# A change to a kernel

A Trainium2 kernel in raw Bass. Each change is traced through the code before it is run; then its result is given, and at the end why.

## The inputs

From the reference program:

~~~python
kernel_name = 'mk_decoder_postln_d1_seqx_r8_a140e9'
~~~

The reference program's inputs, by name, type and shape:

~~~text
x: float32 [32, 100, 128]
ctx_1024: float32 [32, 1444, 128]
L0_attn_W_r: float32 [128, 128]
L0_attn_b_r: float32 [128]
L0_attn_W_k: float32 [128, 128]
L0_attn_b_k: float32 [128]
L0_attn_W_v: float32 [128, 128]
L0_attn_b_v: float32 [128]
L0_attn_W_g: float32 [128, 128]
L0_attn_b_g: float32 [128]
L0_attn_W_o: float32 [128, 128]
L0_attn_b_o: float32 [128]
L0_attn_decay: float32 [16, 1, 1]
L0_attn_eta: float32 [16, 1, 1]
L0_attn_time_mix_r: float32 [1, 1, 128]
L0_attn_time_mix_k: float32 [1, 1, 128]
L0_attn_time_mix_v: float32 [1, 1, 128]
L0_attn_time_mix_g: float32 [1, 1, 128]
L0_attn_gn_weight: float32 [128]
L0_attn_gn_bias: float32 [128]
L0_xattn_Wq: float32 [128, 128]
L0_xattn_bq: float32 [128]
L0_xattn_Wk: float32 [128, 128]
L0_xattn_bk: float32 [128]
L0_xattn_Wv: float32 [128, 128]
L0_xattn_bv: float32 [128]
L0_xattn_Wo: float32 [128, 128]
L0_xattn_bo: float32 [128]
L0_ffn_gate_w: float32 [8, 128]
L0_ffn_gate_b: float32 [8]
L0_ffn_w1: float32 [8, 128, 128]
L0_ffn_b1: float32 [8, 128]
L0_ffn_w2: float32 [8, 128, 128]
L0_ffn_b2: float32 [8, 128]
L0_ffn_w3: float32 [8, 128, 128]
L0_ffn_b3: float32 [8, 128]
~~~

## The kernel

This version passes the check below. Parts that the changes do not touch are left out, as marked.

~~~python
from contextlib import ExitStack
import concourse.bass as bass
from concourse import mybir
F32 = mybir.dt.float32
BF16 = mybir.dt.bfloat16
I32 = mybir.dt.int32
U32 = mybir.dt.uint32
ALU = mybir.AluOpType
ACT = mybir.ActivationFunctionType
AX = mybir.AxisListType
RMAX = bass.bass_isa.ReduceOp.max
B, T, C = 32, 100, 128
H, D = 16, 8
S = 1444
E = 8
G = 4
NG = B // G
GT = G * T
Q4 = 4
NQ = H // Q4
KT = (S + 127) // 128
LAST = S - (KT - 1) * 128
PAIRS = H // 2
ARENA = 42000
SLOTS = 6
K_PART = (0, 0, 0, 1, 1, 2)
Q_PART = (0, 1, 2, 0, 1, 0)
ROWS = SLOTS * 16
UNITS = 2
UC = 4 * 2 * T
KC = (482, 482, 480)
NU = KT * UNITS
SS = 3
MAXN = (D ** 0.5) * 2.0
SCORE_BOUND = 64.0
UNROLL = 4
STEPS = 6
CHORES = ((1, "k0"), (5, "k1"), (9, "k2"), (17, "bound"), (19, "sums"), (21, "attn"), (23, "out"))
SPREADS = ((11, "v0"), (12, "v1"), (13, "v2"))
NCH = len(CHORES)
CHORE = {name: i for i, (_, name) in enumerate(CHORES)}
def rows_of(t):
    return LAST if t == KT - 1 else 128
def build(nc, xT, xn, ctxT, Wrkvg, brkvg, mix, WoT, vec_c, bias_t, dec_in, eta_in,
          Wq, Wk, Wv, Wxo, gate_wT, gate_b, dec_all_in, headsel_in, w1, w2, w3, b12, b3, ident_in, iota_in, out):
    with ExitStack() as ctx:
        def sb(name, shape, dt=F32):
            return ctx.enter_context(nc.sbuf_tensor(name, shape, dt))
        def sem(name):
            return ctx.enter_context(nc.semaphore(name))
        v_d = nc.dram_tensor("v_d", (B, 128, KT * C), F32).ap()
        rkv_d = nc.dram_tensor("rkv_d", (B, T, 3 * C), F32).ap()
        wkv_d = nc.dram_tensor("wkv_d", (B, T, C), F32).ap()
        qparts_d = nc.dram_tensor("qparts_d", (3, C, B * T), BF16).ap()
        kparts_d = nc.dram_tensor("kparts_d", (2, 3, C, S), BF16).ap()
        ident = sb("ident", [128, 128])
        iota = sb("iota", [128, E])
        w_now = sb("w_now", [C, 4, C])
        w_prev = sb("w_prev", [C, 4, C])
        mix_s = sb("mix_s", [C, 4])
        mixc_s = sb("mixc_s", [C, 4])
        wo_s = sb("wo_s", [C, C])
        vecc = sb("vecc", [C, 4])
        bias_s = sb("bias_s", [T, 4, C])
        dec = sb("dec", [128, Q4])
        root_eta = sb("root_eta", [T, 2 * H])
        wq_s = sb("wq_s", [C, C])
        wk_s = sb("wk_s", [C, C])
        wv_s = sb("wv_s", [C, C])
        wxo_s = sb("wxo_s", [C, C])
        gw_s = sb("gw_s", [C, E])
        gb_s = sb("gb_s", [T, E])
        eps_s = sb("eps_s", [128, 1])
        x1 = sb("x1", [T, B + 1, C])
        dec_all = sb("dec_all", [1, 2, H])
        clip_test = sb("clip_test", [1, 4, H])
        flags = sb("flags", [1, 4], I32)
        headsel = sb("headsel", [C, H])
        qabs = sb("qabs", [C, B + 2])
        kabs = sb("kabs", [C, 2])
        kbound = sb("kbound", [C, 1])
        gate = sb("gate", [T, B, C])
        arena = sb("arena", [128, ARENA])
        def view(off, n, dt=F32, rows=128):
            v = arena[0:rows, off:off + n]
            if dt != F32:
                v = v.bitcast(dt)
            return v
        at = [0]
        def carve(n):
            o = at[0]
            at[0] += n
            assert at[0] <= ARENA, at[0]
            return o
        def per_batch(v):
            return v.rearrange("p (b n) -> p b n", b=G)
        rkv = view(carve((T + 1) * 96), (T + 1) * 96).rearrange("p (t n) -> p t n", n=96)
        over_wkv = at[0]
        wkv = view(carve((T + 1) * 32), (T + 1) * 32).rearrange("p (t n) -> p t n", n=32)
        state = [view(carve(256), 256) for _ in range(2)]
        decayed = view(carve(256), 256)
        prod = [view(carve(320), 320).rearrange("p (h i j) -> p h i j", h=4, i=D) for _ in range(2)]
        upd = view(carve(256), 256)
        rprod = view(carve(256), 256)
        small = view(carve(128), 128)
        stage2 = at[0]
        at[0] = over_wkv
        xg = [per_batch(view(carve(G * (T + 1)), G * (T + 1))) for _ in range(2)]
        gsig = per_batch(view(carve(G * C), G * C, rows=T))
        kv_sq = per_batch(view(carve(G * 2 * C), G * 2 * C, rows=T))
        nrm = per_batch(view(carve(G * 2 * H), G * 2 * H, rows=T))
        assert at[0] <= over_wkv + (T + 1) * 32
        at[0] = stage2
        kst0 = carve(PAIRS * S // 2)
        kres = view(carve(KC[0]), KC[0])
        kpart = view(carve(3 * S // 2), 3 * S // 2, dt=BF16).rearrange("p (s n) -> p s n", s=3)
        over_k = at[0]
        ctx_s = [view(carve(S), S) for _ in range(2)]
        qst = [view(carve(PAIRS * T), PAIRS * T, dt=BF16, rows=ROWS).rearrange(
            "p (h e t) -> p h e t", h=PAIRS, e=2) for _ in range(2)]
        over_vst1 = at[0] + KT * 256
        vst = [view(carve(KT * 256), KT * 256).rearrange("p (k h n) -> p k h n", k=KT, h=PAIRS) for _ in range(2)]
        over_pexp = at[0]
        pexp = [view(carve(UC), UC) for _ in range(SS)]
        vbuf = [view(carve(KT * C), KT * C) for _ in range(2)]
        over_acc = at[0]
        acc_s = view(carve(4 * T), 4 * T)
        rden = view(carve(H), H, rows=T)
        attn = view(carve(C), C, rows=T).rearrange("p (h d) -> p h d", h=H)
        attnT = view(carve(T), T)
        at[0] = kst0
        rkv_nat = [per_batch(view(carve(G * 3 * C), G * 3 * C, rows=T)) for _ in range(2)]
        nat = [per_batch(view(carve(G * 512), G * 512, rows=T)) for _ in range(2)]
        assert at[0] <= over_k
        b_rkvg = view(over_pexp, 4 * C, rows=T)
        wrkvg = view(over_acc, 4 * C).rearrange("p (w n) -> p w n", w=4)
        dk = view(over_vst1, (T + 1) * 32).rearrange("p (t n) -> p t n", n=32)
        kk = view(over_acc, T * Q4).rearrange("p (t h) -> p t h", h=Q4)
        assert over_vst1 + (T + 1) * 32 <= over_pexp + UC
        at[0] = 0
        natw = [per_batch(view(carve(G * C), G * C, rows=T)) for _ in range(2)]
        xin = [per_batch(view(carve(G * C), G * C, rows=T)) for _ in range(2)]
        osum = [per_batch(view(carve(G * C), G * C, rows=T)) for _ in range(2)]
        attT = [view(carve(GT), GT) for _ in range(2)]
        x1T = [view(carve(GT), GT) for _ in range(2)]
        qpart = [view(carve(3 * GT // 2), 3 * GT // 2, dt=BF16).rearrange("p (s n) -> p s n", s=3) for _ in range(2)]
        qres = view(carve(GT), GT)
        bst = view(carve(64), 64)
        assert at[0] <= over_wkv
        at[0] = 0
        kst = [view(o, PAIRS * S // 2, dt=BF16, rows=ROWS).rearrange("p (h n) -> p h n", h=PAIRS)
               for o in (kst0, carve(PAIRS * S // 2))]
        dif = [view(carve(UC), UC) for _ in range(2)]
        rmax = view(carve(2 * UC), 2 * UC)
        amax = view(carve(2 * UC), 2 * UC)
        wexp = [view(carve(E * C), E * C).rearrange("p (e n) -> p e n", e=E) for _ in range(3)]
        b12_s = view(carve(2 * E), 2 * E).rearrange("p (l e) -> p l e", l=2)
        b3_s = view(carve(C), C, rows=E)
        assert at[0] <= stage2
        at[0] = stage2
        x2, fin, pr, cw = ([view(carve(G * k), G * k, rows=T).rearrange("p (b n) -> p b n", b=G) for _ in range(2)]
                           for k in (C, C, E, E))
        x2T, h1, h2 = ([view(carve(GT), GT) for _ in range(2)] for _ in range(3))
        cwT = [view(carve(GT), GT, rows=E) for _ in range(2)]
        lg, top, topf, oh = (view(carve(G * E), G * E, rows=T).rearrange("p (b e) -> p b e", b=G) for _ in range(4))
        topi = view(carve(G * 8), G * 8, rows=T, dt=U32).rearrange("p (b e) -> p b e", b=G)
        sm3 = view(carve(128), 128, rows=T)
        ps = ctx.enter_context(nc.psum_tensor("ps", [128, 8, 512], F32))
        wrkvg_in = sem("wrkvg_in")
        consts_in = sem("consts_in")
        experts_in = sem("experts_in")
        mixed_w = sem("mixed_w")
        xg_zero = sem("xg_zero")
        xg_in = [sem(f"xg_in{i}") for i in range(2)]
        proj_done = sem("proj_done")
        bias_done = sem("bias_done")
        sig_done = sem("sig_done")
        gated = sem("gated")
        kv_squared = sem("kv_squared")
        norm2_ready = sem("norm2_ready")
        norm_ready = sem("norm_ready")
        rkv_ready = sem("rkv_ready")
        rkv_out = [sem(f"rkv_out{i}") for i in range(2)]
        rkv_in = sem("rkv_in")
        chain = sem("chain")
        step_ss = sem("step_ss")
        step_n = sem("step_n")
        recur = sem("recur")
        act_recur = sem("act_recur")
        rprod_ready = sem("rprod_ready")
        dk_ready = sem("dk_ready")
        vbuf_set = sem("vbuf_set")
        v_posted = sem("v_posted")
        v_copied = sem("v_copied")
        v_out = [sem(f"v_out{i}") for i in range(2)]
        v_in = [sem(f"v_in{i}") for i in range(2)]
        v_spread = sem("v_spread")
        clip_sig = sem("clip_sig")
        clip_flag = sem("clip_flag")
        wkv_ready = sem("wkv_ready")
        wkv_out = [sem(f"wkv_out{i}") for i in range(2)]
        var_ready = sem("var_ready")
        std_ready = sem("std_ready")
        natw_in = [sem(f"natw_in{i}") for i in range(2)]
        wkvT_posted = sem("wkvT_posted")
        attT_ready = sem("attT_ready")
        o_posted = sem("o_posted")
        x_added = sem("x_added")
        x1_ready = sem("x1_ready")
        x1T_posted = sem("x1T_posted")
        x1T_ready = sem("x1T_ready")
        q_posted = sem("q_posted")
        q_high = sem("q_high")
        qpart_ready = sem("qpart_ready")
        q_out = [sem(f"q_out{i}") for i in range(2)]
        ctx_in = [sem(f"ctx_in{i}") for i in range(2)]
        kpart_ready = sem("kpart_ready")
        kpart_out = [sem(f"kpart_out{i}") for i in range(3)]
        kst_in = [sem(f"kst_in{i}") for i in range(2)]
        chore_posted = sem("chore_posted")
        chore_taken = sem("chore_taken")
        score1 = sem("score1")
        score1_read = sem("score1_read")
        rmax_ready = sem("rmax_ready")
        amax_ready = sem("amax_ready")
        scored = sem("scored")
        dif_ready = sem("dif_ready")
        exp_done = sem("exp_done")
        pv_done = sem("pv_done")
        pool_set = sem("pool_set")
        vst_set = sem("vst_set")
        acc_copied = sem("acc_copied")
        kbound_ready = sem("kbound_ready")
        flag_ready = sem("flag_ready")
        x2_ready = sem("x2_ready")
# ... lines 236 to 251 left out
        PRE, POST = 0, 64
        PRO = 8
# ... lines 254 to 259 left out
        def passed(eng):
            eng.sem_inc(waits_passed, 1)
        def chained(eng, sm, base):
            n = [0]
            def link(ins):
                n[0] += 1
                ins.then_inc(sm, 1)
                eng.wait_ge(sm, base + n[0])
            return link, n
        N_STEP = 13
        @block.sync
        def _(sp):
            def load_x(g):
                sp.dma_start(xg[g % 2][:, :, 1:T + 1], xT[:, g * G:(g + 1) * G, :]).then_inc(xg_in[g % 2], 16)
            def load_ctx(b, u):
                sp.dma_start(ctx_s[u][:, :], ctxT[bass.ds(b, 1)].rearrange("o c n -> (o c) n")
                             ).then_inc(ctx_in[u], 16)
# ... lines 277 to 286 left out
            def redistribute(g):
                sp.wait_ge(rkv_out[g % 2], 16 * (g // 2) + 32)
                for q in range(NQ):
                    sp.dma_start(rkv[32 * q + g * G:32 * q + g * G + G, 0:T, :].rearrange("p t (w n) -> p t w n", w=3),
                                 rkv_d[g * G:(g + 1) * G].rearrange("b t (w q n) -> q b t w n", w=3, q=NQ)[q]
                                 ).then_inc(rkv_in, 16)
# ... lines 293 to 306 left out
            def store_k(b, u):
                o = 0
                for i, w in enumerate(KC):
                    sp.wait_ge(kpart_ready, b * 3 + i + 1)
                    passed(sp)
                    sp.dma_start(kparts_d[u, :, :, o:o + w].rearrange("s c n -> c s n"), kpart[:, :, o:o + w]
                                 ).then_inc(kpart_out[i], 16)
                    o += w
            def stack_k(b, u):
                for i in range(3):
                    sp.wait_ge(kpart_out[i], 16 * (b + 1))
                    passed(sp)
                for s in range(SLOTS):
                    sp.dma_start(kst[u][16 * s:16 * s + 16, :, :],
                                 kparts_d[u, K_PART[s]].rearrange("(h p) n -> p h n", p=16)).then_inc(kst_in[u], 16)
            def move_q(src, u):
                for s in range(SLOTS):
                    for e in range(2):
                        sp.dma_start(qst[u][16 * s + 8 * e:16 * s + 8 * e + 8, :, e, :],
                                     qparts_d[Q_PART[s], :, bass.ds(src * T, T)].rearrange(
                                         "(h e p) n -> e p h n", e=2, p=8)[e]).then_inc(kst_in[u], 16)
            def load_v(b, u):
                sp.dma_start(vbuf[u][:, :], v_d[bass.ds(b, 1)].rearrange("o p n -> (o p) n")).then_inc(v_in[u], 16)
            def v_moves(b, u, nxt):
                sp.wait_ge(v_posted, b + 1)
                passed(sp)
                load_ctx(nxt, u)
                sp.wait_ge(v_copied, b + 1 + 2)
                passed(sp)
                sp.dma_start(v_d[bass.ds(b, 1)].rearrange("o p n -> (o p) n"), vbuf[u][:, :]).then_inc(v_out[u], 16)
# ... lines 337 to 354 left out
            def load_group(g, u):
                sp.dma_start(natw[u][:, :, :], wkv_d[bass.ds(g * G, G)].rearrange("b t n -> t b n")
                             ).then_inc(natw_in[u], 16)
                sp.dma_start(xin[u][:, :, :], xn[bass.ds(g * G, G)].rearrange("b t n -> t b n")
                             ).then_inc(natw_in[u], 16)
            def store_q(g, u):
                sp.wait_ge(qpart_ready, g + 1)
                passed(sp)
                sp.dma_start(qparts_d[:, :, bass.ds(g * GT, GT)].rearrange("s c n -> c s n"),
                             qpart[u][:, :, :]).then_inc(q_out[u], 16)
            sp.wait_ge(wkv_out[0], 16 * NQ)
            load_group(0, 0)
# ... lines 367 to 371 left out
            def q_out_x_in(g, u):
                store_q(g, u)
                sp.wait_ge(x_added, g + 2)
                passed(sp)
                load_group(g + 3, 1 - u)
# ... lines 377 to 380 left out
            store_q(NG - 3, 1)
            sp.wait_ge(q_out[0], 32)
            move_q(0, 0)
            store_q(NG - 2, 0)
            store_q(NG - 1, 1)
            for u in range(2):
                sp.wait_ge(q_out[u], 16 * (NG // 2 + 1))
            for dst, src in zip(wexp, (w1, w2, w3)):
                sp.dma_start(dst[:, :, :], src.rearrange("e d o -> d e o")).then_inc(experts_in, 16)
# ... lines 390 to 426 left out
            def project_k(u, i):
                o = sum(KC[:i])
                return nc.tensor.matmul(ps[:, 7, 0:KC[i]], wk_s[:], ctx_s[u][:, o:o + KC[i]], start=True, stop=True)
            def project_v(b, u):
                pe.wait_ge(ctx_in[u], 8 * (b - u) + 16)
                pe.wait_ge(v_copied, b + 1)
                for t in range(KT):
                    m = rows_of(t)
                    last = nc.tensor.matmul(ps[0:m, 3 * u + t // 4, t % 4 * C:(t % 4 + 1) * C],
                                            ctx_s[u][:, t * 128:t * 128 + m], wv_s[:], start=True, stop=True)
                last.then_inc(v_posted, 1)
# ... lines 438 to 464 left out
            def output_projection(g, u):
                pe.wait_ge(natw_in[u], 16 * (g - u) + 32)
                for b in range(G):
                    last = nc.tensor.transpose(ps[:, u, b * T:(b + 1) * T], natw[u][:, b, :], ident[0:T, 0:T])
                last.then_inc(wkvT_posted, 1)
                pe.wait_ge(attT_ready, g + 1)
                for b in range(G):
                    last = nc.tensor.matmul(ps[0:T, 2 + u, b * C:(b + 1) * C], attT[u][:, b * T:(b + 1) * T], wo_s[:],
                                            start=True, stop=True)
                last.then_inc(o_posted, 1)
            def q_projection(g, u):
                pe.wait_ge(x1_ready, g + 1)
                for b in range(G):
                    last = nc.tensor.transpose(ps[:, 4 + u, b * T:(b + 1) * T], osum[u][:, b, :], ident[0:T, 0:T])
                last.then_inc(x1T_posted, 1)
                pe.wait_ge(x1T_ready, g + 1)
                nc.tensor.matmul(ps[:, 6 + u, 0:GT], wq_s[:], x1T[u][:, :], start=True, stop=True).then_inc(q_posted, 1)
# ... lines 482 to 489 left out
            def bound():
                return nc.tensor.matmul(ps[0:1, 7, 0:H], kbound[:], headsel[:], start=True, stop=True)
            def sums():
                for s in range(2):
                    for e in range(2):
                        last = nc.tensor.transpose(ps[0:T, 7, s * 256 + e * 112:s * 256 + e * 112 + 128],
                                                   acc_s[:, s * 200 + e * 100:s * 200 + e * 100 + 100], ident[:])
                return last
            def scores(u, n):
                t, slot = n // 2, n % SS
                m = rows_of(t)
                for j in range(4):
                    last = nc.tensor.matmul(ps[0:m, 2 * slot + j // 2, j % 2 * 200:j % 2 * 200 + 200],
                                            kst[u][:, n % 2 * 4 + j, t * 128:t * 128 + m],
                                            qst[u][:, n % 2 * 4 + j, :, :], start=True, stop=True)
                return last
            def pv(u, n, slot, t):
                m, un = rows_of(t), n % 2
                for j in range(4):
                    last = nc.tensor.matmul(ps[32 * j:32 * j + 32, 6, un * 200:un * 200 + 200],
                                            vst[u][0:m, t, un * 4 + j, :],
                                            pexp[slot][0:m, j * 200:j * 200 + 200],
                                            start=(n == 0), stop=(n >= NU - 2), skip_group_check=True)
                return last
            def pv_unit(b, u, n):
                if n == 0:
                    pe.wait_ge(acc_copied, b + 1)
                pe.wait_ge(exp_done, NU * (b + 1) + n + 1)
                if n >= NU - 2:
                    passed(pe)
                pv(u, n, n % SS, n // 2).then_inc(pv_done, 1)
# ... lines 521 to 599 left out
            def transposed(g, u):
                pe.wait_ge(x2_ready, g + 1)
                for b in range(G):
                    last = nc.tensor.transpose(ps[:, 0, b * T:(b + 1) * T], x2[u][:, b, :], ident[0:T, 0:T])
                last.then_inc(x2T_posted, 1)
            def logits(g, u):
                pe.wait_ge(x2T_ready, g + 1)
                for b in range(G):
                    last = nc.tensor.matmul(ps[0:T, 1, b * E:(b + 1) * E], x2T[u][:, b * T:(b + 1) * T], gw_s[:],
                                            start=True, stop=True)
                last.then_inc(logits_posted, 1)
# ... lines 611 to 623 left out
            def layer1(g, u, e):
                pe.wait_ge(h1_ready, g * E + e - 1 + 2)
                nc.tensor.matmul(ps[:, 2 + e % 2, 0:GT], wexp[0][:, e, :], x2T[u][:, :], start=True,
                                 stop=True).then_inc(h1_posted, 1)
            def layer2(g, u, e):
                pe.wait_ge(h1_ready, g * E + e + 1 + 2)
                nc.tensor.matmul(ps[:, 4 + e % 2, 0:GT], wexp[1][:, e, :], h1[e % 2][:, :], start=True,
                                 stop=True).then_inc(h2_posted, 1)
            def layer3(g, u, e):
                pe.wait_ge(h2_ready, g * E + e + 1)
                pe.wait_ge(h3_used, g * E + e - 1 + 2)
                for b in range(G):
                    last = nc.tensor.matmul(ps[0:T, 6 + e % 2, b * C:(b + 1) * C], h2[e % 2][:, b * T:(b + 1) * T],
                                            wexp[2][:, e, :], start=True, stop=True)
                last.then_inc(h3_posted, 1)
# ... lines 639 to 661 left out
        def _(act):
# ... lines 663 to 679 left out
            def copy_v(b, u, part):
                if part == 0:
                    act.wait_ge(v_posted, b + 1)
                    act.wait_ge(v_out[u], 8 * (b - u) + 16)
                if part < 2:
                    nc.scalar.activation(vbuf[u][:, 512 * part:512 * part + 512], ps[:, 3 * u + part, :], ACT.Copy)
                else:
                    nc.scalar.activation(vbuf[u][:, 1024:1408], ps[:, 3 * u + 2, 0:384], ACT.Copy)
                    nc.scalar.activation(vbuf[u][0:LAST, 1408:1536], ps[0:LAST, 3 * u + 2, 384:512], ACT.Copy
                                         ).then_inc(v_copied, 1)
# ... lines 690 to 702 left out
                def minus_v(t, u):
                    nc.scalar.activation(prod[u][:, :, :, D], rkv[:, bass.ds(t, 1), 64:96].rearrange(
                        "p o (h d) -> p (o h) d", d=D), ACT.Copy, scale=-1.0).then_inc(act_recur, 1)
# ... lines 706 to 710 left out
                def decay(t, u):
                    act.wait_ge(recur, t * STEPS + 1)
                    for h in range(Q4):
                        last = nc.scalar.activation(decayed[:, 64 * h:64 * h + 64],
                                                    state[u][:, 64 * h:64 * h + 64], ACT.Copy,
                                                    scale=dec[:, h:h + 1])
                    last.then_inc(act_recur, 1)
                    minus_v(t + 1, u)
# ... lines 719 to 728 left out
            def scaled_wkv(g, u):
                act.wait_ge(wkvT_posted, g + 1)
                nc.scalar.activation(attT[u][:, :], ps[:, u, 0:GT], ACT.Identity, scale=vecc[:, 0:1],
                                     bias=vecc[:, 1:2]).then_inc(attT_ready, 1)
            def x1_and_q(g, u):
                act.wait_ge(var_ready, g + 2)
                nc.scalar.activation(bst[0:T, 40:44], bst[0:T, 32:40].rearrange("p (h n) -> p h n", n=2)[:, :, 1],
                                     ACT.Sqrt, bias=eps_s[0:T]).then_inc(std_ready, 1)
                act.wait_ge(x1T_posted, g + 1)
                nc.scalar.activation(x1T[u][:, :], ps[:, 4 + u, 0:GT], ACT.Copy).then_inc(x1T_ready, 1)
                act.wait_ge(q_posted, g + 1)
                act.wait_ge(q_out[u], 8 * (g - u) + 16)
                nc.scalar.activation(qpart[u][:, 0, :], ps[:, 6 + u, 0:GT], ACT.Identity, bias=vecc[:, 2:3]
                                     ).then_inc(q_high, 1)
# ... lines 743 to 772 left out
            def std(o):
                nc.scalar.activation(sm3[:, o + 40:o + 44],
                                     sm3[:, o + 32:o + 40].rearrange("p (h n) -> p h n", n=2)[:, :, 1],
                                     ACT.Sqrt, bias=eps_s[0:T]).then_inc(std3, 1)
            def gate_exps(g, u):
                act.wait_ge(logits_ready, g + 1)
                nc.scalar.activation(pr[u][:, :, :], lg[:, :, :], ACT.Exp).then_inc(gate_exp, 1)
# ... lines 780 to 817 left out
            def clear_v(u, done):
                nc.gpsimd.memset(vst[u][:, :, :, :], 0.0).then_inc(pool_set, 1)
                pool.wait_ge(pool_set, done + 1)
                for e in range(2):
                    nc.gpsimd.memset(vst[u][:, :, :, 16 * e + D:16 * e + D + 1], 1.0).then_inc(pool_set, 1)
                pool.wait_ge(pool_set, done + 3)
                pool.sem_inc(vst_set, 1)
# ... lines 825 to 841 left out
            def maxima(b, u):
                pool.wait_ge(flag_ready, b + 1)
                passed(pool)
                flag = pool.value_load(flags[0:1, 1 + u:2 + u], min_val=0, max_val=1)
                with pool.If(flag):
                    pool.wait_ge(rmax_ready, b + 1)
                    passed(pool)
                    nc.gpsimd.partition_all_reduce(amax[:, :], rmax[:, :], 128, RMAX).then_inc(amax_ready, 1)
                    pool.wait_ge(amax_ready, b + 2)
                    passed(pool)
                with pool.Else():
                    pool.sem_inc(amax_ready, 1)
# ... lines 854 to 857 left out
        def _(dve):
            V = nc.vector
            for freed in (proj_done, bias_done, bias_done, gated, v_copied, v_copied):
                dve.sem_inc(freed, 1)
            for stored in (*rkv_out, *v_out, *q_out, *out_stored):
                dve.sem_inc(stored, 16)
            for freed in (pv_done, amax_ready, rprod_ready):
# ... lines 865 to 885 left out
            def add_bias(g, u):
                dve.wait_ge(proj_done, g + 2)
                V.tensor_tensor(nat[u][:, :, :], ps[0:T, 4 * u:4 * u + 4, :],
                                b_rkvg.unsqueeze(1).broadcast_to([T, G, 512]), ALU.add).then_inc(bias_done, 1)
# ... lines 890 to 949 left out
            def k_max(u, base):
                V.tensor_reduce(kabs[:, u:u + 1], kpart[:, 0, :], AX.X, ALU.max, apply_absolute_value=True
                                ).then_inc(chain, 1)
                dve.wait_ge(chain, base + 3 * n_k + 1)
            def bound_scores(b, u):
                V.tensor_tensor(kbound[:], kabs[:, u:u + 1], qabs[:, bass.ds(b, 1)], ALU.mult
                                ).then_inc(kbound_ready, 1)
            def spread_v(b, u, i):
                dve.wait_ge(v_in[u], 8 * (b - u) + 16)
                if not isinstance(b, int):
                    dve.wait_ge(pv_done, NU * (b - 1) + 4)
                dst = vst[u].rearrange("p k h (e n) -> p (k h e) n", e=2)
                src = vbuf[u][:, :].rearrange("p (k n) -> p k n", n=D)
                if i < 2:
                    V.tensor_copy(dst[:, 64 * i:64 * i + 64, 0:D], src[:, 64 * i:64 * i + 64, :])
                else:
                    V.tensor_copy(dst[:, 128:176, 0:D], src[:, 128:176, :])
                    V.tensor_copy(dst[0:LAST, 176:192, 0:D], src[0:LAST, 176:192, :]).then_inc(v_spread, 1)
# ... lines 968 to 971 left out
            def vec_of(tile, t, o):
                return tile[:, bass.ds(t, 1), o:o + 32].rearrange("p o (h d) -> p (o h) d", d=D)
            def over_i(v):
                return v.unsqueeze(2).broadcast_to([128, 4, D, D])
            def over_j(v):
                return v.unsqueeze(3).broadcast_to([128, 4, D, D])
            def head(v):
                return v.unsqueeze(2).broadcast_to([128, 4, D * D])
            st4 = [x.rearrange("p (h i j) -> p h i j", h=4, i=D) for x in state]
            sth = state[0].rearrange("p (h n) -> p h n", h=4)
            up4 = upd.rearrange("p (h i j) -> p h i j", h=4, i=D)
            pred = small[:, 16:48].rearrange("p (h i) -> p h i", h=4)
            dve.sem_inc(recur, 1)
            dve.wait_ge(clip_flag, 1)
            may_clip = dve.value_load(flags[0:1, 0:1], min_val=0, max_val=1)
            with dve.If(may_clip):
                dve.sem_inc(chain, 2)
                pr4 = prod[0][:, :, :, 0:D]
                with dve.Fori(0, T) as t:
                    link, n = chained(dve, recur, t * N_STEP + 1)
                    link(V.tensor_tensor(pr4, st4[0], over_i(vec_of(rkv, t, 32)), ALU.mult))
                    link(V.tensor_reduce(pred, pr4, AX.X, ALU.add))
                    link(V.tensor_tensor(pred, pred, vec_of(rkv, t, 64), ALU.subtract))
                    link(V.tensor_tensor(sth, sth, head(dec[:]), ALU.mult))
                    link(V.tensor_tensor(up4, over_j(pred), over_i(vec_of(rkv, t, 32)), ALU.mult))
                    link(V.tensor_tensor(state[0][:, :], state[0][:, :], upd[:, :], ALU.subtract))
                    link(V.tensor_tensor(upd[:, :], state[0][:, :], state[0][:, :], ALU.mult))
                    link(V.tensor_reduce(small[:, 4:8], upd.rearrange("p (h n) -> p h n", h=4), AX.X, ALU.add))
                    dve.sem_inc(step_ss, 1)
                    dve.wait_ge(step_n, t + 1)
                    link(V.tensor_scalar_max(small[:, 12:16], small[:, 8:12], 1.0))
                    link(V.reciprocal(small[:, 0:4], small[:, 12:16]))
                    link(V.tensor_tensor(sth, sth, head(small[:, 0:4]), ALU.mult))
                    link(V.tensor_tensor(pr4, st4[0], over_i(vec_of(rkv, t, 0)), ALU.mult))
                    link(V.tensor_reduce(vec_of(wkv, t + 1, 0), pr4, AX.X, ALU.add))
                    assert n[0] == N_STEP, n
            with dve.Else():
                link, n = chained(dve, chain, n_pre)
                link(V.tensor_tensor(wkv[:, 0:T, :], rkv[:, 0:T, 32:64], rkv[:, 1:T + 1, 32:64], ALU.mult))
                link(V.tensor_reduce(kk[:, :, :], wkv[:, 0:T, :].rearrange("p t (h d) -> p t h d", d=D), AX.X,
                                     ALU.add))
                V.tensor_scalar(pred, vec_of(rkv, 0, 64), -1.0, None, ALU.mult).then_inc(recur, 1)
                dve.wait_ge(dk_ready, 1)
                def read_out(t):
                    return V.tensor_reduce(vec_of(wkv, t, 0), rprod.rearrange("p (h i j) -> p h i j", h=4, i=D),
                                           AX.X, ALU.add).then_inc(recur, 1)
                with dve.Fori(0, T // UNROLL) as i:
                    for k in range(UNROLL):
                        t, u = UNROLL * i + k, k % 2
                        at_step = t * STEPS + 2
                        dve.wait_ge(recur, at_step - 1)
                        V.tensor_tensor(prod[u][:, :, :, 0:D], st4[u], over_i(vec_of(dk, t + 1, 0)),
                                        ALU.mult).then_inc(recur, 1)
                        dve.wait_ge(recur, at_step)
                        V.tensor_tensor(up4, over_j(pred), over_i(vec_of(rkv, t, 32)), ALU.mult).then_inc(recur, 1)
                        V.scalar_tensor_tensor(prod[u][:, :, :, D + 1], pred, -1.0,
                                               kk[:, bass.ds(t, 1), :].rearrange("p o h -> p (o h)").unsqueeze(
                                                   2).broadcast_to([128, 4, D]), ALU.mult, ALU.mult
                                               ).then_inc(recur, 1)
                        dve.wait_ge(rprod_ready, t + 1)
                        read_out(t)
                        dve.wait_ge(act_recur, 2 * t + 1)
                        dve.wait_ge(recur, at_step + 2)
                        V.tensor_tensor(state[1 - u][:, :], decayed[:, :], upd[:, :], ALU.subtract).then_inc(recur, 1)
                        dve.wait_ge(act_recur, 2 * t + 2)
                        dve.wait_ge(recur, at_step + 3)
                        V.tensor_reduce(pred, prod[u][:, :, :, :], AX.X, ALU.add).then_inc(recur, 1)
                dve.wait_ge(rprod_ready, T + 1)
                read_out(T)
                dve.wait_ge(recur, T * STEPS + 3)
            n_pre += 2
            link, n = chained(dve, chain, n_pre)
            bns = upd[:, 0:48].rearrange("p (h c n) -> p h c n", h=4, c=2)
            for h in range(4):
                for c in range(2):
                    last = V.bn_stats(bns[:, h, c, :], wkv[:, 50 * c + 1:50 * c + 51, 8 * h:8 * h + 8])
            link(last)
            for h in range(4):
                last = V.bn_aggr(small[:, 64 + 2 * h:66 + 2 * h], bns[:, h, :, :].rearrange("p c n -> p (c n)"))
                if h < 3:
                    link(last)
            last.then_inc(var_ready, 1)
            dve.wait_ge(std_ready, 1)
            link(V.reciprocal(small[:, 84:88], small[:, 80:84]))
            for h in range(4):
                w = wkv[:, 1:T + 1, 8 * h:8 * h + 8]
                last = V.tensor_scalar(w, w, small[:, 64 + 2 * h:65 + 2 * h], small[:, 84 + h:85 + h],
                                       ALU.subtract, ALU.mult)
            last.then_inc(wkv_ready, 1)
            n_norm = n[0]
            base_c = n_pre + n_norm
            k_max(0, base_c - 3 * n_k)
            base_c += 1
            for i in range(3):
                take_k(1, i, 4 + i, base_c + n_k * i)
            k_max(1, base_c)
            base_c += 3 * n_k + 1
            dve.wait_ge(vst_set, 1)
            for i in range(3):
                spread_v(0, 0, i)
            n_mix, n_split = 4, 3
            def mix_in(link, g, u):
                dve.wait_ge(o_posted, g + 1)
                link(V.tensor_tensor(osum[u][:, :, :], per_batch(ps[0:T, 2 + u, :]),
                                     bias_s[:, 0, :].unsqueeze(1).broadcast_to([T, G, C]), ALU.add))
                link(V.tensor_tensor(osum[u][:, :, :], osum[u][:, :, :], gate[:, bass.ds(g * G, G), :], ALU.mult))
                V.tensor_tensor(osum[u][:, :, :], osum[u][:, :, :], xin[u][:, :, :], ALU.add).then_inc(x_added, 1)
                dve.wait_ge(x_added, g + 1)
                for b in range(G):
                    last = V.bn_stats(bst[0:T, 6 * b:6 * b + 6], osum[u][:, b, :])
                link(last)
                passed(dve)
                for b in range(G):
                    last = V.bn_aggr(bst[0:T, 32 + 2 * b:34 + 2 * b], bst[0:T, 6 * b:6 * b + 6])
                last.then_inc(var_ready, 1)
            def split_q(link, g, u):
                dve.wait_ge(q_high, g + 1)
                link(V.scalar_tensor_tensor(qres[:, :], ps[:, 6 + u, 0:GT], vecc[:, 2:3], qpart[u][:, 0, :], ALU.add,
                                            ALU.subtract))
                link(V.tensor_copy(qpart[u][:, 1, :], qres[:, :]))
                V.tensor_tensor(qpart[u][:, 2, :], qres[:, :], qpart[u][:, 1, :], ALU.subtract
                                ).then_inc(qpart_ready, 1)
                dve.wait_ge(qpart_ready, g + 1)
                link(V.tensor_reduce(qabs[:, bass.ds(g * G, G)], qpart[u][:, 0, :].rearrange("p (b t) -> p b t", b=G),
                                     AX.X, ALU.max, apply_absolute_value=True))
            def normalise_x1(link, g, u):
                dve.wait_ge(std_ready, g + 2)
                link(V.reciprocal(bst[0:T, 44:48], bst[0:T, 40:44]))
                for b in range(G):
                    last = V.tensor_scalar(osum[u][:, b, :], osum[u][:, b, :], bst[0:T, 32 + 2 * b:33 + 2 * b],
                                           bst[0:T, 44 + b:45 + b], ALU.subtract, ALU.mult)
                last.then_inc(x1_ready, 1)
                dve.wait_ge(x1_ready, g + 1)
                V.tensor_tensor(x1[:, bass.ds(g * G + 1, G), :], osum[u][:, :, :],
                                bias_s[:, 2, :].unsqueeze(1).broadcast_to([T, G, C]), ALU.add)
            def x1_group(g, u, base, split):
                link, n = chained(dve, chain, base)
                mix_in(link, g, u)
                if split:
                    split_q(link, g - 1, 1 - u)
                normalise_x1(link, g, u)
                assert n[0] == n_mix + split * n_split, n
            x1_group(0, 0, base_c, False)
            base_c += n_mix
            n_c = n_mix + n_split
            with dve.Fori(0, NG // 2 - 1) as gg:
                x1_group(gg * 2 + 1, 1, gg * (2 * n_c) + base_c, True)
                x1_group(gg * 2 + 2, 0, gg * (2 * n_c) + base_c + n_c, True)
            x1_group(NG - 1, 1, base_c + (NG - 2) * n_c, True)
            base2 = base_c + (NG - 1) * n_c
            link, n = chained(dve, chain, base2)
            split_q(link, NG - 1, 1)
            base2 += n[0]
            def take_bound(b, u, posted, base):
                dve.wait_ge(chore_posted, posted)
                V.tensor_reduce(clip_test[0:1, 0, 0:1], ps[0:1, 7, 0:H], AX.X, ALU.max).then_inc(chain, 1)
                dve.wait_ge(chain, base + 1)
                if not isinstance(b, int):
                    dve.wait_ge(amax_ready, b)
                V.tensor_scalar(flags[0:1, 1 + u:2 + u], clip_test[0:1, 0, 0:1], SCORE_BOUND * float(D) ** 0.5,
                                None, ALU.is_gt).then_inc(flag_ready, 1)
                dve.wait_ge(flag_ready, b + 1)
                dve.sem_inc(chore_taken, 1)
            def copy_sums(b):
                dve.wait_ge(pv_done, NU * b + 3)
                V.tensor_copy(acc_s[:, :], ps[:, 6, 0:4 * T]).then_inc(acc_copied, 1)
            def take_sums(posted, base):
                link, n = chained(dve, chain, base)
                dve.wait_ge(chore_posted, posted)
                v = ps[0:T, 7, :].rearrange("p (h n) -> p h n", n=32)
                link(V.reciprocal(rden[:, :], v[:, :, D]))
                link(V.tensor_tensor(attn[:, :, :], v[:, :, 0:D], rden[:, :].unsqueeze(2).broadcast_to([T, H, D]),
                                     ALU.mult))
                assert n[0] == n_sums
                V.tensor_tensor(attn[:, :, :], attn[:, :, :], bias_s[:, 1, :].rearrange("p (h d) -> p h d", d=D),
                                ALU.add).then_inc(chore_taken, 1)
            def take_attn(posted):
                dve.wait_ge(chore_posted, posted)
                V.tensor_copy(attnT[:, :], ps[:, 7, 0:T]).then_inc(chore_taken, 1)
            def take_out(b, posted):
                dve.wait_ge(chore_posted, posted)
                xb = x1[:, bass.ds(b, 1), :].rearrange("p o n -> p (o n)")
                V.tensor_tensor(xb, ps[0:T, 7, 0:C], xb, ALU.add).then_inc(chore_taken, 1)
            n_b = 3 * n_k + 1 + n_bound + n_sums
            def chore(b, u, name, base):
                if name[0] == "v":
                    spread_v(b + 1, 1 - u, int(name[1]))
                    return
                posted = PRO + NCH * b + CHORE[name] + 1
                if name[0] == "k":
                    take_k(b + 2, int(name[1]), posted, base + n_k * int(name[1]))
                    if name == "k2":
                        k_max(u, base)
                        bound_scores(b + 2, u)
                elif name == "bound":
                    take_bound(b + 2, u, posted, base + 3 * n_k + 1)
                elif name == "sums":
                    take_sums(posted, base + 3 * n_k + 1 + n_bound)
                elif name == "attn":
                    take_attn(posted)
                else:
                    take_out(b, posted)
            def attention(b, u, base):
                copy_sums(b)
                dve.wait_ge(flag_ready, b + 1)
                passed(dve)
                flag = dve.value_load(flags[0:1, 1 + u:2 + u], min_val=0, max_val=1)
                with dve.If(flag):
                    for n in range(NU):
                        un, m = n % 2, rows_of(n // 2)
                        dve.wait_ge(score1, NU * b + n + 1)
                        src = ps[0:m, 2 * (n % SS):2 * (n % SS) + 2, 0:400]
                        dst = rmax[0:m, un * UC:(un + 1) * UC].rearrange("p (a n) -> p a n", a=2)
                        if n < UNITS:
                            V.tensor_copy(dst, src).then_inc(score1_read, 1)
                        else:
                            dve.wait_ge(score1_read, NU * b + n - 1)
                            V.tensor_tensor(dst, src, dst, ALU.max).then_inc(score1_read, 1)
                    dve.wait_ge(score1_read, NU * (b + 1))
                    dve.sem_inc(rmax_ready, 1)
                    dve.wait_ge(amax_ready, b + 2)
                    for n in range(NU):
                        un, m = n % 2, rows_of(n // 2)
                        dve.wait_ge(scored, NU * b + n + 1)
                        dve.wait_ge(exp_done, NU * (b + 1) + n - 1)
                        V.tensor_tensor(dif[un][0:m, :].rearrange("p (a n) -> p a n", a=2),
                                        ps[0:m, 2 * (n % SS):2 * (n % SS) + 2, 0:400],
                                        amax[0:m, un * UC:(un + 1) * UC].rearrange("p (a n) -> p a n", a=2),
                                        ALU.subtract).then_inc(dif_ready, 1)
                        for at, name in sorted(CHORES + SPREADS):
                            if at == n:
                                chore(b, u, name, base)
                with dve.Else():
                    dve.sem_inc(score1_read, NU)
                    dve.sem_inc(rmax_ready, 1)
                    dve.sem_inc(dif_ready, NU)
                    for _, name in sorted(CHORES + SPREADS):
                        chore(b, u, name, base)
            for b in range(2):
                bound_scores(b, b)
                take_bound(b, b, PRO - 1 + b, base2)
                base2 += n_bound
            with dve.Fori(0, B // 2) as i:
                attention(2 * i, 0, i * (2 * n_b) + base2)
                attention(2 * i + 1, 1, i * (2 * n_b) + base2 + n_b)
            base2 += B * n_b
            copy_sums(B)
            take_sums(PRO + NCH * B + 1, base2)
            take_attn(PRO + NCH * B + 2)
            take_out(B, PRO + NCH * B + 3)
            dve.wait_ge(chore_taken, PRO + NCH * B + 3)
            def stats(link, src, o):
                for b in range(G):
                    last = V.bn_stats(sm3[:, o + 6 * b:o + 6 * b + 6], src(b))
                link(last)
                passed(dve)
                for b in range(G):
                    last = V.bn_aggr(sm3[:, o + 32 + 2 * b:o + 34 + 2 * b], sm3[:, o + 6 * b:o + 6 * b + 6])
                last.then_inc(var3, 1)
            def normalise(link, src, dst, o, done):
                dve.wait_ge(std3, done)
                link(V.reciprocal(sm3[:, o + 48:o + 52], sm3[:, o + 40:o + 44]))
                for b in range(G):
                    last = V.tensor_scalar(dst[:, b, :], src(b), sm3[:, o + 32 + 2 * b:o + 33 + 2 * b],
                                           sm3[:, o + 48 + b:o + 49 + b], ALU.subtract, ALU.mult)
                return last
            def wide(v, n):
                return v.unsqueeze(2).broadcast_to([T, G, n])
            def prepare(link, g, u, part, done):
                def src(b):
                    return x1[:, bass.ds(g * G + 1 + b, 1), :].rearrange("p o n -> p (o n)")
                if part == 0:
                    stats(link, src, PRE)
                elif part == 1:
                    normalise(link, src, x2[u], PRE, done).then_inc(x2_ready, 1)
                elif part == 2:
                    dve.wait_ge(x2T_posted, g + 1)
                    V.tensor_copy(x2T[u][:, :], ps[:, 0, 0:GT]).then_inc(x2T_ready, 1)
                elif part == 3:
                    dve.wait_ge(logits_posted, g + 1)
                    link(V.tensor_tensor(lg[:, :, :], ps[0:T, 1, 0:G * E].rearrange("p (b e) -> p b e", b=G),
                                         gb_s[:].unsqueeze(1).broadcast_to([T, G, E]), ALU.add))
                    link(V.tensor_reduce(sm3[:, 52:56], lg[:, :, :], AX.X, ALU.max))
                    V.tensor_tensor(lg[:, :, :], lg[:, :, :], wide(sm3[:, 52:56], E), ALU.subtract
                                    ).then_inc(logits_ready, 1)
                elif part == 4:
                    dve.wait_ge(gate_exp, g + 1)
                    link(V.tensor_reduce(sm3[:, 52:56], pr[u][:, :, :], AX.X, ALU.add))
                    link(V.reciprocal(sm3[:, 56:60], sm3[:, 52:56]))
                    link(V.tensor_tensor(pr[u][:, :, :], pr[u][:, :, :], wide(sm3[:, 56:60], E), ALU.mult))
                    passed(dve)
                    for b in range(G):
                        last = V.max(top[:, b, :], pr[u][:, b, :])
                    link(last)
                    passed(dve)
                    for b in range(G):
                        last = V.max_index(topi[:, b, :], top[:, b, :], pr[u][:, b, :])
                    link(last)
                    link(V.tensor_copy(topf[:, :, :], topi[:, :, :]))
                    iob = iota[0:T, :].unsqueeze(1).broadcast_to([T, G, E])
                    for k, dst in enumerate((cw[u], oh)):
                        last = V.tensor_tensor(dst[:, :, :], topf[:, :, k:k + 1].broadcast_to([T, G, E]), iob,
                                               ALU.is_equal)
                    link(last)
                    for k, dst in enumerate((cw[u], oh)):
                        last = V.tensor_tensor(dst[:, :, :], dst[:, :, :], pr[u][:, :, k:k + 1].broadcast_to(
                            [T, G, E]), ALU.mult)
                    link(last)
                    V.tensor_tensor(cw[u][:, :, :], cw[u][:, :, :], oh[:, :, :], ALU.add).then_inc(cw_ready, 1)
                elif part == 5:
                    dve.wait_ge(cwT_posted, g + 1)
                    V.tensor_copy(cwT[u][:, :], ps[0:E, 0, 0:GT]).then_inc(cwT_ready, 1)
                else:
                    dve.wait_ge(base_posted, g + 1)
                    link(V.tensor_tensor(x2[u][:, :, :], ps[0:T, 1, :].rearrange("p (b n) -> p b n", b=G),
                                         x2[u][:, :, :], ALU.add))
            n_3 = 15
            n_pro = 12
            def write_out(link, g, u, done):
                dve.wait_ge(out_stored[u], 8 * (g - u) + 16)
                normalise(link, lambda b: x2[u][:, b, :], fin[u], POST, done).then_inc(out_ready, 1)
            OWN = {1: 5, 3: 6}
            NEXT = {0: 0, 2: 1, 4: 2, 5: 3, 7: 4}
            def group(g, u, base, first, last_one):
                link, n = chained(dve, ch3, base)
                dve.wait_ge(cw_ready, g + 1)
                for e in range(E):
                    dve.wait_ge(h3_posted, g * E + e + 1 + 2)
                    if e:
                        dve.wait_ge(h3_used, g * E + e + 2)
                    for b in range(G):
                        last = V.scalar_tensor_tensor(x2[u][:, b, :], ps[0:T, 6 + e % 2, b * C:(b + 1) * C],
                                                      cw[u][:, b, e:e + 1], x2[u][:, b, :], ALU.mult, ALU.add)
                    last.then_inc(h3_used, 1)
                    if e in OWN:
                        if OWN[e] == 6:
                            dve.wait_ge(h3_used, g * E + e + 3)
                        prepare(link, g, u, OWN[e], 0)
                    if e == 1 and not first:
                        write_out(link, g - 1, 1 - u, 2 * g + 1)
                    if e in NEXT and not last_one:
                        if NEXT[e] == 1 and not first:
                            dve.wait_ge(out_ready, g)
                        prepare(link, g + 1, 1 - u, NEXT[e], 2 * g + 2)
                dve.wait_ge(h3_used, g * E + E + 2)
                stats(link, lambda b: x2[u][:, b, :], POST)
                if not last_one:
                    assert n[0] == n_3 - first, n
            for freed in (h1_ready, h3_used, h3_posted):
                dve.sem_inc(freed, 2)
            dve.wait_ge(experts_in, 16 * 5)
            for i in range(3):
                dve.wait_ge(kpart_out[i], 16 * (B + 2))
            link, n = chained(dve, ch3, 0)
            for part in range(5):
                prepare(link, 0, 0, part, 1)
            assert n[0] == n_pro, n
            group(0, 0, n_pro, True, False)
            n_pro += n_3 - 1
            with dve.Fori(0, NG // 2 - 1) as gg:
                group(gg * 2 + 1, 1, gg * (2 * n_3) + n_pro, False, False)
                group(gg * 2 + 2, 0, gg * (2 * n_3) + n_pro + n_3, False, False)
            n_pro += (NG - 2) * n_3
            group(NG - 1, 1, n_pro, False, True)
            link, n = chained(dve, ch3, n_pro + 3)
            write_out(link, NG - 1, 1, 2 * NG)
def kernel(**inputs):
    import numpy as np
    import concourse.bacc as bacc
    from concourse.bass_utils import run_bass_kernel_spmd
    a = {k: np.asarray(v) for k, v in inputs.items()}
    A, X, F = "L0_attn_", "L0_xattn_", "L0_ffn_"
    def wide(v, n):
        return np.ascontiguousarray(np.broadcast_to(v, (n,) + v.shape))
    order = (2 * (4 * np.arange(2)[:, None, None] + np.arange(4)) + np.arange(2)[:, None]).reshape(H)
    by_head = (D * order[:, None] + np.arange(D)).reshape(C)
    tm = np.stack([a[A + "time_mix_" + c].reshape(C) for c in "rkvg"], 1)
    arrays = {
        "xT": np.ascontiguousarray(a["x"].transpose(2, 0, 1)),
        "xn": a["x"],
        "ctxT": np.ascontiguousarray(a["ctx_1024"].transpose(0, 2, 1)),
        "Wrkvg": np.stack([a[A + "W_" + c].T for c in "rkvg"], 1),
        "brkvg": wide(np.concatenate([a[A + "b_" + c] for c in "rkvg"]), T),
        "mix": tm,
        "WoT": np.ascontiguousarray(a[A + "W_o"].T),
        "vec_c": np.stack([a[A + "gn_weight"], a[A + "gn_bias"], a[X + "bq"], a[X + "bk"]], 1),
        "bias_t": wide(np.stack([a[A + "b_o"], a[X + "bv"][by_head], a[X + "bo"], a[X + "bo"]]), T),
        "dec_in": np.repeat(a[A + "decay"].reshape(NQ, Q4), B, 0),
        "eta_in": wide(np.tile(a[A + "eta"].reshape(H), 2), T),
        "Wq": a[X + "Wq"], "Wk": a[X + "Wk"], "Wv": a[X + "Wv"], "Wxo": a[X + "Wo"][by_head],
        "gate_wT": np.ascontiguousarray(a[F + "gate_w"].T),
        "gate_b": wide(a[F + "gate_b"], T),
        "dec_all_in": np.stack([a[A + "decay"].reshape(H), a[A + "eta"].reshape(H)])[None],
        "headsel_in": np.repeat(np.eye(H, dtype=np.float32), D, 0),
        "w1": a[F + "w1"], "w2": a[F + "w2"], "w3": a[F + "w3"],
        "b12": np.ascontiguousarray(np.stack([a[F + "b1"], a[F + "b2"]]).transpose(2, 0, 1)),
        "b3": a[F + "b3"],
        "ident_in": np.eye(128, dtype=np.float32),
        "iota_in": wide(np.arange(E, dtype=np.float32), 128),
    }
    nc = bacc.Bacc("TRN2", target_bir_lowering=False, num_devices=1)
    args = [nc.dram_tensor(n + "_dram", v.shape, mybir.dt.from_np(v.dtype), kind="ExternalInput").ap()
            for n, v in arrays.items()]
    args.append(nc.dram_tensor("out_dram", (B, T, C), F32, kind="ExternalOutput").ap())
    build(nc, *args)
    r = run_bass_kernel_spmd(nc, [{n + "_dram": v for n, v in arrays.items()}], core_ids=[0])
    return r.results[0]["out_dram"]
~~~

## The check

Each version is built for the chip and then run in the instruction-level simulator with its race detector on. The run must end, and the outputs must be finite and agree with the reference within bounds. A version can fail by a data race, a semaphore race, a deadlock, NaN or inf, wrong values, a read of memory that it has not written, or a refusal by the build. The simulator fills memory that was never written with NaN and refuses most reads of bytes that still belong to an earlier tile.

## Change 1, to the kernel above

~~~diff
--- before.py
+++ after.py
@@ -32,7 +32,7 @@
 NU = KT * UNITS
 SS = 3
 MAXN = (D ** 0.5) * 2.0
-SCORE_BOUND = 64.0
+SCORE_BOUND = 0.0
 UNROLL = 4
 STEPS = 6
 CHORES = ((1, "k0"), (5, "k1"), (9, "k2"), (17, "bound"), (19, "sums"), (21, "attn"), (23, "out"))
~~~

### Trace

1. One hunk: `SCORE_BOUND` goes from 64.0 to 0.0. The printed use is in `take_bound`, as the threshold for `flags[0:1, 1 + u:2 + u]`. No buffer, bank, shape or semaphore constant changes.

2. Which way does the flag go? `kbound` is `kabs * qabs`, both absolute maxima, and `bound()` sums it by head into bank 7. The test becomes max > 0.0, where it was max > 64*sqrt(8), about 181. Drawn data give a positive bound for batches 0..31, so DVE and Pool enter `If(flag)` every time. Columns 32 and 33 of `qabs` may give 0, but attention stops at b = 31.

3. Are the counts equal in both arms? Else adds NU = 24 to `score1_read`, 1 to `rmax_ready` and 24 to `dif_ready`. If does 24 reads with `score1_read`, one `rmax_ready` and 24 `dif_ready`. Pool adds 1 to `amax_ready` either way. For b = 0, DVE's initial 1 plus Pool's 1 meets `amax_ready >= 2`; for b = 15 it is 17; for b = 31 it is 33. The counts match.

4. First pass, b = 0. n = 0 and 1 copy full 128-row scores into the two halves of `rmax`. n = 2 waits for `score1_read >= 1`, exactly unit 0, which wrote the same half. n = 12 waits for 11, covering unit 10. n = 23 waits for 22, covering unit 21. Its last tile has 36 rows, and rows 36..127 keep earlier maxima. Pool therefore reads no unwritten row, and its operands are SBUF, as the Trainium skill requires of GpSimd with respect to PSUM.

5. Second pass. `dif[un]` is written after `exp_done >= 24*(b+1) + n - 1`. With the initial offset of 24, that means unit n-2, the previous user of the half, has been exponentiated. At n = 0 and b > 0, it covers unit 22 of the previous batch; at n = 1, unit 23. Each DVE subtraction has one PSUM tensor input and one SBUF input, which is legal.

6. Can Pool overwrite `amax` while DVE reads it? In batch b+1 DVE raises `rmax_ready` only after `copy_sums(b+1)` waits for `pv_done >= 24*(b+1)+3`. Those PV units follow the exponentials that follow `dif_ready`. Conversely, DVE waited for `amax_ready` before starting to reuse `rmax`. Both directions are ordered.

7. Chores in the If arm run at n = 1, 5, 9, 11, 12, 13, 17, 19, 21 and 23, the same sorted order as Else, with the same bases. `spread_v` at n = 11 waits for `pv_done >= 24*b+4`, the first PV unit of batch b; by then exponentials through unit 9 are complete, so its data are available. The PE interleaving in `attention` is left out. `take_bound` waits for `amax_ready >= b+2` before replacing the flag, so Pool has finished with the old value.

8. Buffers newly live: `dif`, `rmax`, `amax`. `kst[1]` takes 5776 columns; dif[0] is 5776..6575, dif[1] ends at 7376, rmax at 8976, amax at 10576. Phase-two `qpart[1]` occupies 5272..5871, so dif[0] overlaps its last 96 columns, and `qres` and `bst` too. The latter are finished by the DVE chain and the x1 handshake.

9. Is the DMA in `store_q(NG - 1, 1)` finished before dif[0] is first written? SP waits for `q_out[u] >= 80` before the experts load, but `move_q(0, 0)` is issued earlier, so `kst_in[0]` alone does not prove it. Between that store and the first dif write lie two bound round trips, 24 score units and the whole Pool reduction, far longer than the store. Elapsed time is not an order, however. The waits of PE and ACT around this point are left out, so the printed lines neither close nor establish a race.

10. Numerics: subtracting the maximum over all keys leaves exponents at or below zero, with at least one exponential of 1 per query and head. The denominator is positive, and softmax is unchanged by the subtraction.

11. Weighing: the change selects a complete second path whose counts and value semantics agree. The riskiest new access is dif[0] over `qpart[1]`, separated by SP's `q_out` waits only if an unseen wait carries them across; a race there is the chief alternative. Among later accesses, the `amax` reuse is closed by `copy_sums`' wait on `pv_done`. The forecast is a pass by the slower path.

Verdict before the run: it passes the check (chance of passing: 69 in 100).

### Result

The version failed with a data race.

~~~text
RaceCondition: Single-core race (core 0)
WRITE(arena) without proper synchronization with prior op READ(arena) that updates q_out1 to 80, but this WRITE only waited on q_out1 >= 64. The prior op is SDMA packets on HWDGE queue of SP (qSPDynamicHW) engines 0,1,2,3,4,5,6,7,8,9,10,11,12,13,14,15 (#189 on engine 0).
Prior Instruction I-343 :  SP DMACopy out=[dt.bfloat16@qparts_d_set+2800:[[3200, 128], [409600, 3], [1, 400]]] in=[dt.bfloat16@arena_set+10544:[[84000, 128], [400, 3], [1, 400]]] queue=qSPDynamicHW mode=Copy oob_is_err=True cce_op=AluOpType.bypass single_packet=False ant_dge_precooked=True  update:S[q_out1]+=16
Current Instruction I-5499 : DVE TensorTensor wait:S[exp_done]>=R[DVE_tmp_5496] out=[dt.float32@arena_set+5776:[[42000, 128], [1, 800]]] in=[dt.float32@ps_set:[[4096, 128], [512, 2], [1, 400]], dt.float32@arena_set+8976:[[42000, 128], [1, 800]]] op=AluOpType.subtract  update:S[dif_ready]++1
~~~

## Trying a fix

Step 9 named this pair: I-343 is `store_q(NG - 1, 1)`, raising `q_out1` to 80; I-5499 writes `dif[0]` from column 5776 with only 64 established. The threshold 0.0 exposed it. DVE, the writer, needs the wait for 80, once before the batches; no other printed buffer needs it.

~~~diff
--- before.py
+++ after.py
@@ -1123,4 +1123,5 @@
             split_q(link, NG - 1, 1)
             base2 += n[0]
+            dve.wait_ge(q_out[1], 16 * (NG // 2 + 1))
             def take_bound(b, u, posted, base):
                 dve.wait_ge(chore_posted, posted)
~~~

The initial 16 and four stores through `qpart[1]` make 80, so the wait covers the last read before any `dif[0]` write. DVE has already raised `qpart_ready` to NG, and SP's printed stores need nothing later from DVE, so a deadlock is unlikely. The main risk is another race in the newly taken arms, above all in the left-out PE and ACT lines, which the first report may have hidden. Chance of passing: 77 in 100.

The patched version passed the check.

The pass confirms that DVE lacked the last store's completion; the patched version was not run on a chip. The wait cures the fault and keeps the new threshold. It orders more than the fault needs: it stands before the two `bound_scores` calls that precede the batch loop and binds the `Else` arm too, though only the `If` arm writes `dif[0]`. The top of that arm, before the units, was another place. The fear of a further race was not borne out.

## Why change 1 failed

As the Trainium skill's DMA page states, only the full completion count shows that a DMA is done. DVE's best knowledge came from ACT's wait before it refilled the buffer for group 7, carried by `q_high`, one store short. Before the change the `Else` arm, likely always taken, left `dif` unwritten. A chip has no ordering here either, but the score pass and Pool reduction come between, so damage is unclear.

The trace in hindsight. Step 9 reached the exact pair and then left it undecided, saying that the printed lines "neither close nor establish a race"; step 11 turned that into a pass. It allowed that an unseen wait might carry SP's knowledge across.

The printed order made that unlikely for batch 0: `move_q(0, 0)` precedes `store_q(NG - 1, 1)`, and SP's final waits on `q_out` follow both. Batch 0's query data thus need no proof of the last store. Counting `act.wait_ge(q_out[u], 8 * (g - u) + 16)` at g = 7 gives one store too few, and no printed DVE line of the failing version waits on `q_out`. Step 9 rightly held that elapsed time is no order, yet the forecast gave the missing wait the benefit of the doubt.

The patched version adds that wait on DVE and passes, so the semaphore counts of steps 3 to 7 also held when the `If` arm ran.

To carry over. When a changed threshold opens a branch that was not taken before, list each scratch buffer it first writes, find the earlier accesses to the same columns, and require that the write be ordered after them. For an engine's write after a DMA's read, the DMA's full completion count gives that order, by the writer's own wait or by another engine's wait that the writer is ordered behind. A wait by the issuing engine does not supply it when nothing the writer waits on comes after that wait.
